# A change to a kernel

A Trainium2 kernel in raw Bass. Each change is traced through the code before it is run; then its result is given, and at the end why.

## The inputs

From the reference program:

~~~python
kernel_name = 'mk_adaln_ffn_d2_seqx_r4_87d449'
~~~

The reference program's inputs, by name, type and shape:

~~~text
x: float32 [64, 64, 1024]
cond_128: float32 [64, 128]
fside_S_0: float32 [64]
L0_cond_weight: float32 [64, 16, 9]
L0_cond_c_weight: float32 [64, 128]
L0_ffn_weight: float32 [1024, 1024]
L1_cond_W0: float32 [128, 128]
L1_cond_b0: float32 [128]
L1_cond_W1: float32 [128, 128]
L1_cond_b1: float32 [128]
L1_cond_W2: float32 [128, 8]
L1_cond_b2: float32 [8]
L1_cond_weight: float32 [8, 64, 64, 1]
L1_cond_bias_k: float32 [8, 64]
L1_ffn_W: float32 [1024, 1024]
L1_ffn_b: float32 [1024]
L1_ffn_A: float32 [1024, 32]
L1_ffn_Bmat: float32 [32, 1024]
L1_ffn_LiMEs: float32 [8, 32]
~~~

## The kernel

This version passes the check below. Parts that the changes do not touch are left out, as marked.

~~~python
from contextlib import ExitStack
import numpy as np
import concourse.bass as bass
from concourse import mybir
F32 = mybir.dt.float32
F16 = mybir.dt.float16
BF16 = mybir.dt.bfloat16
U32 = mybir.dt.uint32
I32 = mybir.dt.int32
ALU = mybir.AluOpType
ACT = mybir.ActivationFunctionType
AX = mybir.AxisListType
RMAX = bass.bass_isa.ReduceOp.absmax
P = 128
B, CH, L = 64, 64, 1024
GRP, CG = 4, 16
TAPS = 9
PH = 8
MB = L // PH
NT = B // 2
NL = L // P
HALF = L // 2
NK, HID = 8, 128
R, E = 32, 8
NTOK = B * CH
NANCH = NTOK // 2
NJ = NANCH // P
ZW = 64 + R + E
QMAX = 127.0
MAGIC = 12582912.0
EXPMASK = 0x7F800000
TOP = 13
def program(nc, x, cond, fside, w_conv, w_ctx, w_q, mlp_w0, mlp_b0, mlp_w1, mlp_b1, mlp_w2, mlp_b2,
            mix_w, mix_b, w_ffn, b_ffn, w_a, w_b, limes, out):
    ctx = ExitStack()
    with ctx:
        ctx.enter_context(nc.allow_non_contiguous_dma(reason="small weights"))
        def sb(name, shape, dt):
            return ctx.enter_context(nc.sbuf_tensor(name, shape, dt))
        sems = {}
        def sem(name):
            if name not in sems:
                sems[name] = ctx.enter_context(nc.semaphore(name))
            return sems[name]
# ... lines 45 to 49 left out
        x2_cols = stage[:, NTOK:NTOK + 2 * L].bitcast(F16).rearrange("p (s h c t) -> p s h c t", s=2, h=2, c=NL)
        xb = stage[:, NTOK + 2 * L:NTOK + 4 * L].rearrange("p (s l) -> p s l", s=2)
        wqT = sb("wqT", [P, PH, L], BF16)
        mixT = sb("mixT", [P, NT, P], F32)
        mixb_all = sb("mixb_all", [P, NT, P], F32)
        kw = mixb_all[0:NK, :, :].rearrange("k a t -> k (a t)").rearrange("k (o i) -> k o i", o=CH)
        x_in = sb("x_in", [P, 4, L], F32)
        x_blk = sb("x_blk", [P, 4, 2, PH, CG], F32)
        x_ph = sb("x_ph", [P, 2, GRP, MB + 1], F32)
        yb = sb("yb", [P, 8, MB], F32)
        yv = sb("yv", [P, 8, MB], F32)
        yq = sb("yq", [P, 8, MB], BF16)
        yqT = sb("yqT", [P, PH, P], BF16)
        f16 = sb("f16", [P, L], F16)
        x1 = sb("x1", [P, 2, L], F32)
        u = sb("u", [P, L], F32)
        wsc_b = sb("wsc_b", [P, L], F32)
        bias_b = sb("bias_b", [P, L], F32)
        ident = sb("ident", [P, P], F32)
# ... lines 69 to 97 left out
        z_w = sb("z_w", [P, NL, ZW], F16)
        scal = sb("scal", [P, 16], F32)
        rowmax = sb("rowmax", [P, 8], F32)
        chanmax = sb("chanmax", [8, CG], F32)
        chanmax_rep = sb("chanmax_rep", [8, PH, CG], F32)
        yscale = sb("yscale", [P, 8], F32)
        yinv = sb("yinv", [P, 8], F32)
        tok_junk = sb("tok_junk", [P, CG], F32)
        tok_scale = sb("tok_scale", [P, 4], F32)
        x1max = sb("x1max", [P, 1], F32)
        x1max_all = sb("x1max_all", [P, 1], F32)
        pool_turn = sb("pool_turn", [1, 2], F32)
        bound = sb("bound", [P, 2], F32)
        t_pair = sb("t_pair", [P, 4, 2], F32)
        t_all = sb("t_all", [P, NT, 2], F32)
        z_lo = sb("z_lo", [R + E, P], F32)
        limes_nat = sb("limes_nat", [E, R], F32)
        limesT = sb("limesT", [R, E], F32)
        b_rank = sb("b_rank", [R, L], F32)
# ... lines 117 to 127 left out
        ps = ctx.enter_context(nc.psum_tensor("ps", [P, 8 * 512], F32))
        def bank(n, k=1):
            return ps[:, n * 512:(n + k) * 512]
        ps_ph, ps_conv, ps_acc, ps_mix, ps_tr, ps_small = bank(0), bank(1, 2), bank(3, 2), bank(5), bank(6), bank(7)
        ps_trb = ps_tr.bitcast(BF16)
        x2_dram = nc.dram_tensor("x2_scratch", [NT, P, 2 * L], F16, kind="Internal").ap()
        xb_dram = nc.dram_tensor("xb_scratch", [NT, P, L], F32, kind="Internal").ap()
        def mix_bank(n, e):
            return bank(n)[e * CH:(e + 1) * CH, :].rearrange("p (o t) -> p o t", t=NT)
        def mix_block(n, e):
            return mixT[e * CH:(e + 1) * CH, :, e * CH + 16 * n:e * CH + 16 * n + 16].rearrange("p t o -> p o t")
        x_t = x.rearrange("(t b) c l -> t (b c) l", b=2)
        out_t = out.rearrange("(t b) c l -> t (b c) l", b=2)
        block = ctx.enter_context(nc.Block())
        def at(i, c, k=1, d=0):
            return i * (4 * k) + (k * c + d)
        def wait(eng, name, val):
            if not isinstance(val, int) or val > 0:
                eng.wait_ge(sem(name), val)
        def bodies(eng, body):
            for t in range(-1, 4):
                body(0, t, lambda o, t=t: 0 <= t + o < NT)
            n = NT // 4 - 2
            with eng.Fori(0, n) as i:
                for c in range(4, 8):
                    body(i, c, lambda o: True)
            for t in range(NT - 4, NT + 3):
                body(n, t - 4 * n, lambda o, t=t: 0 <= t + o < NT)
        @block.sync
        def _(sp):
            sp.dma_start(w_conv_nat[:, :, :], w_conv).then_inc(sem("conv_w_loaded"), 16)
            sp.dma_start(cond_nat[:, :], cond).then_inc(sem("cond_loaded"), 16)
            sp.dma_start(w_ctx_nat[:, :], w_ctx).then_inc(sem("cond_loaded"), 16)
            sp.dma_start(x_in[:, 0, :], x_t[0]).then_inc(sem("x_loaded0"), 16)
            for a in range(2):
                sp.dma_start(wq_nat.rearrange("p (a l) -> p a l", a=NL)[:, 4 * a:4 * a + 4, :],
                             w_q.rearrange("(a p) l -> p a l", p=P)[:, 4 * a:4 * a + 4, :]).then_inc(sem(f"wq_loaded{a}"), 16)
            for t in range(1, 4):
                sp.dma_start(x_in[:, t, :], x_t[t]).then_inc(sem(f"x_loaded{t}"), 16)
            sp.dma_start(w_nat, w_ffn.rearrange("(a p) l -> p a l", p=P)).then_inc(sem("w_loaded"), 16)
            sp.wait_ge(sem("conv_wT_ready"), 2)
            sp.wait_ge(sem("conv_w_zeroed"), 1)
            for p in range(PH):
                v = (p + 4) % PH
                sp.dma_start(conv_w[p * CG:(p + 1) * CG, :, v:v + TAPS, :], conv_wT[:, :, :, :]).then_inc(sem("conv_w_ready"), 16)
            def step(i, c, load=True, xb_out=True, x2_out=True):
                if load:
                    wait(sp, "x1_ready", at(i, c, 2, -6))
                    sp.dma_start(x_in[:, c % 4, :], x_t[at(i, c)]).then_inc(sem(f"x_loaded{c % 4}"), 16)
                if xb_out:
                    wait(sp, "xb_ready", at(i, c, 1, -3))
                    sp.dma_start(xb_dram[at(i, c, 1, -4)], xb[:, c % 2, :]).then_inc(sem(f"xb_saved{c % 2}"), 16)
                if x2_out:
                    wait(sp, "lo_ready", at(i, c, 2, -10))
                    sp.dma_start(x2_dram[at(i, c, 1, -6)],
                                 x2_cols[:, c % 2].rearrange("p h c t -> p (h c t)")).then_inc(sem(f"x2_saved{c % 2}"), 16)
            for c in range(4):
                step(1, c, x2_out=c >= 2)
            with sp.Fori(2, NT // 4) as i:
                for c in range(4):
                    step(i, c)
            for c in range(6):
                step(NT // 4, c, load=False, xb_out=c < 4)
            for s in range(2):
                sp.wait_ge(sem(f"x2_saved{s}"), 16 * (NT // 2))
                sp.wait_ge(sem(f"xb_saved{s}"), 16 * (NT // 2))
            def fetch(i, c):
                wait(sp, "h_ready", at(i, c, 1, -3))
                sp.dma_start(x2_in[:, c % 4].rearrange("p h c t -> p (h c t)"), x2_dram[at(i, c)]).then_inc(sem(f"x2_loaded{c % 4}"), 16)
                wait(sp, "out_ready", at(i, c, 2, -6))
                sp.dma_start(xb_in[:, c % 4, :], xb_dram[at(i, c)]).then_inc(sem(f"xb_loaded{c % 4}"), 16)
            for c in range(4):
                fetch(0, c)
            with sp.Fori(1, NT // 4) as i:
                for c in range(4):
                    fetch(i, c)
        @block.tensor
        def _(pe):
# ... lines 206 to 219 left out
            pe.wait_ge(sem("mlp_loaded"), 16 * 6)
            mm(ps_mix[:, 0:B], mw0[:, :], condT[:, :], start=True, stop=True).then_inc(sem("mlp_psum"), 1)
            pe.wait_ge(sem("h_act"), 1)
            mm(ps_mix[:, 64:64 + B], mw1[:, :], h0[:, :], start=True, stop=True).then_inc(sem("mlp_psum"), 1)
            pe.wait_ge(sem("h_act"), 2)
            mm(ps_mix[0:B, 128:128 + NK], h1[:, :], mw2[:, :], start=True, stop=True).then_inc(sem("mlp_psum"), 1)
            pe.wait_ge(sem("att_ready"), 1)
            tr(ps_mix[0:NK, 192:192 + B], att[:, :], ident[0:B, 0:B]).then_inc(sem("mlp_psum"), 1)
# ... lines 228 to 272 left out
            def phases(i, c, s):
                if s == 0:
                    wait(pe, "blk_ready", at(i, c, 1, 1))
                    wait(pe, "ph_ready", at(i, c, 4, 0))
                else:
                    wait(pe, "ph_ready", at(i, c, 4, 2))
                bk = ps_ph.rearrange("p (q m) -> p q m", q=4)
                for m in range(4):
                    last = tr(bk[:, :, m * 32:(m + 1) * 32], x_blk[:, m, s].rearrange("p e c -> p (e c)"), ident[:, :])
                last.then_inc(sem("ph_psum"), 1)
            def conv(i, c):
                wait(pe, "ph_ready", at(i, c, 4, 4))
                wait(pe, "yb_ready", at(i, c))
                for g in range(GRP):
                    o = ps_conv[:, g * 2 * MB:(g + 1) * 2 * MB]
                    w = conv_w[:, g].rearrange("p v c -> p (v c)")
                    xg = x_ph[:, g % 2, g // 2:GRP:2, :]
                    mm(o, w[:, P:2 * P], xg[:, :, 0:MB], start=True, stop=False)
                    last = mm(o, w[:, 0:P], xg[:, :, 1:MB + 1], start=False, stop=True)
                last.then_inc(sem("conv_ready"), 1)
            def max_rows(i, c):
                wait(pe, "rowmax_ready", at(i, c, 1, 1))
                wait(pe, "z_ready", at(i, c, 1, -2))
                tr(ps_small[0:8, 0:P], rowmax[:, :], ident[:, :]).then_inc(sem("rowmaxT_ready"), 1)
            def max_back(i, c):
                wait(pe, "chanmax_ready", at(i, c, 1, 1))
                mm(ps_small[:, 128:136], chanmax_rep[:, :, :].rearrange("p a c -> p (a c)"), ident[0:8, 0:8], start=True, stop=True)
                mm(ps_small[:, 144:144 + CG], set_rows[:, :], chanmax[:, :], start=True, stop=True).then_inc(sem("max_psum"), 1)
            def tokens_out(i, c):
                wait(pe, "yq_ready", at(i, c, 1, 1))
                for s in range(8):
                    last = tr(ps_trb[:, s * P:(s + 1) * P], yq[:, s, :], identb[:, :])
                last.then_inc(sem("yqT_psum"), 1)
            def int_product(i, c, h):
                wait(pe, "yqT_ready", at(i, c, 1, 1))
                wait(pe, "f_ready", at(i, c, 2, h - 1))
                for p in range(PH):
                    last = mm(ps_acc[:, h * HALF:(h + 1) * HALF], yqT[:, p, :], wqT[:, p, h * HALF:(h + 1) * HALF],
                              start=p == 0, stop=p == PH - 1)
                last.then_inc(sem("acc_ready"), 1)
            def mix(i, c, h):
                wait(pe, "x1_ready", at(i, c, 2, 1 + h))
                wait(pe, "u_ready", at(i, c, 2, h))
                for k in range(4):
                    ck = 4 * h + k
                    last = mm(ps_mix[:, k * P:(k + 1) * P], x1[:, c % 2, ck * P:(ck + 1) * P], mixT[:, at(i, c), :],
                              start=True, stop=True)
                last.then_inc(sem("mix_ready"), 1)
            def rank(i, c):
                wait(pe, "lo_ready", at(i, c, 2, 2))
                steps = at(i, c, 1, 3)
                wait(pe, "tok_scale_ready", min(steps, NT) if isinstance(steps, int) else steps)
                for k in range(NL):
                    mm(ps_small[0:ZW, 256:384], z_w[:, k, :], x2_cols[:, c % 2, 0, k, :], start=k == 0, stop=False, skip_group_check=True)
                for k in range(NL):
                    last = mm(ps_small[0:R + E, 256:384], z_w[:, k, 0:R + E], x2_cols[:, c % 2, 1, k, :],
                              start=False, stop=k == NL - 1, skip_group_check=True)
                last.then_inc(sem("z_psum"), 1)
            def body(i, c, on):
                if on(0):
                    conv(i, c)
                if on(-3):
                    rank(i, c - 3)
                if on(1):
                    phases(i, c + 1, 0)
                if on(0):
                    max_rows(i, c)
                if on(-2):
                    mix(i, c - 2, 0)
                if on(0):
                    max_back(i, c)
                if on(-1):
                    int_product(i, c - 1, 0)
                if on(-2):
                    mix(i, c - 2, 1)
                if on(1):
                    phases(i, c + 1, 1)
                if on(-1):
                    int_product(i, c - 1, 1)
                if on(0):
                    tokens_out(i, c)
            pe.wait_ge(sem("conv_w_ready"), 16 * PH)
            pe.wait_ge(sem("x_ph_zeroed"), 2)
            pe.wait_ge(sem("z_w_ready"), 1)
            bodies(pe, body)
            ps_h, ps_g = bank(0, 4), bank(4, 4)
            pe.wait_ge(sem("z_ready"), NT)
            anchors = zT.rearrange("p (j a e) -> p j a e", a=P, e=2)
            for j in range(NJ):
                mm(ps_g[:, j * E:(j + 1) * E], anchors[R:R + E, j, :, 1], ident[R:R + E, R:R + E], start=True, stop=True)
                last = mm(ps_g[:, 512 + j * E:512 + (j + 1) * E], anchors[0:R, j, :, 1], limesT[:, :], start=True, stop=True)
            last.then_inc(sem("logits_psum"), 1)
            def dense(i, c):
                wait(pe, f"x2_loaded{c % 4}", i * 16 + 16 * (c // 4 + 1))
                for h in range(2):
                    wait(pe, "out_ready", at(i, c, 2, h - 3))
                    o = ps_h[:, (c % 2) * L + h * HALF:(c % 2) * L + (h + 1) * HALF]
                    for k in range(NL):
                        for n, (a, w) in enumerate(((0, 0), (0, 1), (1, 0))):
                            mm(o, x2_in[:, c % 4, a, k, :], ffn_wT[:, w, k, h * HALF:(h + 1) * HALF],
                               start=k == 0 and n == 0, stop=False)
            def delta(i, c):
                wait(pe, "z_scaled_ready", at(i, c, 1, 1))
                for h in range(2):
                    o = ps_h[:, (c % 2) * L + h * HALF:(c % 2) * L + (h + 1) * HALF]
                    last = mm(o, z_scaled[:, c % 2, :], b_rank[:, h * HALF:(h + 1) * HALF], start=False, stop=True)
                last.then_inc(sem("h_ready"), 1)
# ... lines 380 to 387 left out
            for k in range(4):
                mm(ps_g[0:R, k * 512:(k + 1) * 512], limes_nat[:, :], gateT[:, k * 512:(k + 1) * 512],
                   start=True, stop=True).then_inc(sem("pmix_psum"), 1)
            delta(0, 0)
            delta(0, 1)
# ... lines 393 to 400 left out
        def _(act):
            A = nc.scalar.activation
# ... lines 403 to 416 left out
            A(conv_wT[:, :, 0:8, :].rearrange("p g k o -> p k g o"), ps_conv[0:CG, 0:512].rearrange("p (k g o) -> p k g o", k=8, g=GRP), ACT.Copy).then_inc(sem("conv_wT_ready"), 1)
            A(conv_wT[:, :, 8, :], ps_conv[0:CG, 512:576].rearrange("p (g o) -> p g o", g=GRP), ACT.Copy).then_inc(sem("conv_wT_ready"), 1)
            act.wait_ge(sem("condT_psum"), 1)
            A(condT[:, :], ps_small[:, 0:B], ACT.Copy).then_inc(sem("condT_ready"), 1)
            A(w_ctxT[:, :], ps_small[:, B:B + CH], ACT.Copy).then_inc(sem("w_ctxT_ready"), 1)
            act.wait_ge(sem("w_ctxT_ready"), 1)
            for g in range(GRP):
# ... lines 424 to 431 left out
            act.wait_ge(sem("mlp_psum"), 4)
            A(attT[:, :], ps_mix[0:NK, 192:192 + B], ACT.Copy).then_inc(sem("attT_ready"), 1)
            for o in range(NL + 1):
                if o < NL:
# ... lines 436 to 438 left out
                    A(yv[:, :, :].rearrange("p a b -> p (a b)"), wq_nat[:, o * L:(o + 1) * L], ACT.Identity,
                      scale=wq_inv[:, o:o + 1]).then_inc(sem("wq_scaled"), 1)
                if o >= 1:
                    act.wait_ge(sem("wqT_psum"), o)
                    bk = (ps_tr if (o - 1) % 2 == 0 else ps_ph).bitcast(BF16)
                    A(wqT[:, :, (o - 1) * P:o * P], bk.rearrange("p (e c) -> p e c", e=PH), ACT.Copy).then_inc(sem("wqT_ready"), 1)
            act.wait_ge(sem("wsc_psum"), 1)
            A(wsc_b[:, :], ps_acc, ACT.Copy).then_inc(sem("wsc_ready"), 1)
            for n in (1, 3):
                act.wait_ge(sem("mix_psum"), n + 1)
                for e in range(2):
                    A(mix_block(n, e), mix_bank(n, e), ACT.Copy).then_inc(sem("mixT_ready"), 1)
            act.wait_ge(sem("w_scale_ready"), 2)
            for c in range(NL):
                act.wait_ge(sem("wT_psum"), c + 1)
                bk = ps_conv if c % 2 == 0 else ps_acc
                A(ffn_wT[:, 0, c, :], bk, ACT.Copy, scale=scal[:, 2:3]).then_inc(sem("w_hi_ready"), 1)
            act.wait_ge(sem("limesT_psum"), 1)
            A(limesT[:, :], ps_small[0:R, 0:E], ACT.Copy).then_inc(sem("limesT_ready"), 1)
            def phase_rows(i, c, s):
                wait(act, "ph_psum", at(i, c, 2, s + 1))
                bk = ps_ph.rearrange("p (q m) -> p q m", q=4)
                A(x_ph[0:64, s, :, 0:MB], bk[0:64], ACT.Copy).then_inc(sem("ph_ready"), 1)
                A(x_ph[64:128, s, :, 1:MB + 1], bk[64:128], ACT.Copy).then_inc(sem("ph_ready"), 1)
            def scale_rows(i, c):
                wait(act, "yinv_ready", at(i, c, 1, 1))
                wait(act, "yq_ready", at(i, c))
                for s in range(8):
                    last = A(yv[:, s, :], yb[:, s, :], ACT.Copy, scale=yinv[:, s:s + 1])
                last.then_inc(sem("yv_ready"), 1)
            def tokens_sb(i, c):
                wait(act, "yqT_psum", at(i, c, 1, 1))
                A(yqT[:, :, :].rearrange("m p (s c) -> m s p c", s=8),
                  ps_trb.rearrange("m (s p c) -> m s p c", s=8, p=PH), ACT.Copy).then_inc(sem("yqT_ready"), 1)
            def high(i, c, h):
                wait(act, "u_ready", at(i, c, 2, 1 + h))
                if h == 0:
                    wait(act, "t_ready", at(i, c, 1, 1))
                    if not isinstance(i, int) or 4 * i + c >= 2:
                        wait(act, f"x2_saved{c % 2}", i * 32 + 16 * (c // 2))
                A(x2_cols[:, c % 2, 0, 4 * h:4 * h + 4, :].rearrange("p c t -> p (c t)"), u[:, h * HALF:(h + 1) * HALF],
                  ACT.Copy, scale=t_pair[:, c % 4, 0:1]).then_inc(sem("hi_ready"), 1)
            def rank_low(i, c):
                wait(act, "z_psum", at(i, c, 1, 1))
                A(z_lo[:, :], ps_small[64:ZW, 256:384], ACT.Copy, scale=t_pair[64:ZW, c % 4, 1:2]).then_inc(sem("z_lo_ready"), 1)
            def body(i, c, on):
                if on(-1):
                    tokens_sb(i, c - 1)
                if on(-3):
                    rank_low(i, c - 3)
                if on(1):
                    phase_rows(i, c + 1, 0)
                if on(-2):
                    high(i, c - 2, 0)
                if on(0):
                    scale_rows(i, c)
                if on(1):
                    phase_rows(i, c + 1, 1)
                if on(-2):
                    high(i, c - 2, 1)
            act.wait_ge(sem("x_ph_zeroed"), 2)
            act.wait_ge(sem("z_w_ready"), 1)
            bodies(act, body)
            act.wait_ge(sem("gate_in_ready"), 1)
            A(gate[:, 3], gate[:, 2], ACT.Exp).then_inc(sem("gate_exp_ready"), 1)
            act.wait_ge(sem("gate_in_ready"), 2)
            A(gate[:, 5], gate[:, 5], ACT.Exp, scale=-2.0).then_inc(sem("gate_exp_ready"), 1)
            act.wait_ge(sem("gateT_psum"), 1)
            for s in range(2):
                act.wait_ge(sem(f"x2_saved{s}"), 16 * (NT // 2))
            A(gateT[:, :], bank(4, 4)[0:E, :], ACT.Copy).then_inc(sem("gateT_ready"), 1)
            def store(i, c):
                wait(act, "out_ready", at(i, c, 2, 2))
                act.dma_start(out_t[at(i, c)], o_sb[:, c % 2, :]).then_inc(sem(f"out_saved{c % 2}"), 16)
# ... lines 513 to 515 left out
            for s in range(2):
                act.wait_ge(sem(f"out_saved{s}"), 16 * (NT // 2))
        @block.gpsimd
        def _(pool):
            g = nc.gpsimd
            g.memset(ident[:, :], 0.0).then_inc(sem("ident_zero"), 1)
            g.memset(identb[:, :], 0.0).then_inc(sem("ident_zero"), 1)
            g.memset(set_rows[:, :], 1.0).then_inc(sem("ident_zero"), 1)
            pool.wait_ge(sem("ident_zero"), 3)
            for m in (ident, identb):
                g.affine_select(out=m[:, :], in_=m[:, :], compare_op=ALU.not_equal, fill=1.0, base=0,
                                pattern=[[-1, P]], channel_multiplier=1).then_inc(sem("ident_ready"), 1)
            g.affine_select(out=set_rows[:, :], in_=set_rows[:, :], compare_op=ALU.is_ge, fill=0.0, base=0,
                            pattern=[[1, P]], channel_multiplier=-CG).then_inc(sem("set_rows_half"), 1)
            pool.wait_ge(sem("set_rows_half"), 1)
            g.affine_select(out=set_rows[:, :], in_=set_rows[:, :], compare_op=ALU.is_ge, fill=0.0, base=CG - 1,
                            pattern=[[-1, P]], channel_multiplier=CG).then_inc(sem("ident_ready"), 1)
            for e in range(2):
                g.memset(mixT[e * CH:(e + 1) * CH, :, (1 - e) * CH:(2 - e) * CH], 0.0).then_inc(sem("mixT_zeroed"), 1)
                pool.wait_ge(sem("mixT_zeroed"), e + 1)
            g.memset(conv_w[:, :, :, :], 0.0).then_inc(sem("conv_w_zeroed"), 1)
            pool.wait_ge(sem("conv_w_zeroed"), 1)
            g.memset(x_ph[0:64, :, :, MB:MB + 1], 0.0).then_inc(sem("x_ph_zeroed"), 1)
            pool.wait_ge(sem("x_ph_zeroed"), 1)
            g.memset(x_ph[64:128, :, :, 0:1], 0.0).then_inc(sem("x_ph_zeroed"), 1)
            pool.wait_ge(sem("x_ph_zeroed"), 2)
            pool.wait_ge(sem("w_max_ready"), 2)
            g.partition_all_reduce(scal[:, 8:10], scal[:, 0:2], P, RMAX).then_inc(sem("w_max_all"), 1)
            pool.wait_ge(sem("mix_max_ready"), 1)
            g.partition_all_reduce(scal[:, 10:11], scal[:, 6:7], P, RMAX).then_inc(sem("mix_max_all"), 1)
            def tile_max(i, c):
                wait(pool, "x1max_ready", at(i, c, 1, 1))
                wait(pool, "t_ready", at(i, c))
                g.tensor_tensor(pool_turn[:, 1:2], pool_turn[:, 0:1], pool_turn[:, 0:1], ALU.add)
                g.partition_all_reduce(x1max_all[:, :], x1max[:, :], P, RMAX).then_inc(sem("x1max_all_ready"), 1)
            def with_bias(i, c):
                wait(pool, "x1_ready", at(i, c, 2, 2))
                if not isinstance(i, int) or 4 * i + c >= 2:
                    wait(pool, f"xb_saved{c % 2}", i * 32 + 16 * (c // 2))
                g.tensor_tensor(xb[:, c % 2, :], x1[:, c % 2, :], bias_b[:, :], ALU.add).then_inc(sem("xb_ready"), 1)
            def add_layer0(i, c, h):
                wait(pool, "f_ready", at(i, c, 2, h + 1))
                if h == 0:
                    wait(pool, "mix_ready", at(i, c, 2, -2))
                    wait(pool, "x1max_ready", at(i, c, 1, -1))
                s = slice(h * HALF, (h + 1) * HALF)
                g.tensor_tensor(x1[:, c % 2, s], x_in[:, c % 4, s], f16[:, s], ALU.add).then_inc(sem("x1_ready"), 1)
            def body(i, c, on):
                if on(-2):
                    tile_max(i, c - 2)
                    with_bias(i, c - 2)
                if on(-1):
                    add_layer0(i, c - 1, 0)
                    add_layer0(i, c - 1, 1)
            g.memset(pool_turn[:, :], 0.0).then_inc(sem("pool_turn_ready"), 1)
            pool.wait_ge(sem("pool_turn_ready"), 1)
            pool.wait_ge(sem("bias_loaded"), 16)
            pool.wait_ge(sem("w_lo_ready"), NL)
            bodies(pool, body)
            pool.wait_ge(sem("gmax_ready"), 2)
            g.partition_all_reduce(gmx[:, 2:4], gmx[:, 0:2], P, RMAX).then_inc(sem("gmax_all"), 1)
        @block.vector
        def _(dve):
            v = nc.vector
            chain = [0]
            def link(ins):
                chain[0] += 1
                ins.then_inc(sem("vector_chain"), 1)
                dve.wait_ge(sem("vector_chain"), chain[0])
            dve.wait_ge(sem("ident_ready"), 3)
            v.tensor_reduce(chan_mask[:, :], ident[:, :].rearrange("p (s c) -> p c s", c=CG), AX.X, ALU.add).then_inc(sem("masks_ready"), 1)
            dve.wait_ge(sem("ctx_psum"), 1)
            dve.wait_ge(sem("fside_loaded"), 16 * PH)
            v.tensor_tensor(ybias[:, :, :].rearrange("p b g -> p g b"), ps_small[:, 128:128 + GRP * B].rearrange("p (g b) -> p g b", g=GRP),
                            fside_b[:, :].unsqueeze(2).to_broadcast([P, GRP, B]), ALU.add).then_inc(sem("ybias_ready"), 1)
            dve.wait_ge(sem("mlp_psum"), 3)
            v.tensor_tensor(att[:, :], ps_mix[0:B, 128:128 + NK], mb2_b[:, :], ALU.add).then_inc(sem("att_logits_ready"), 1)
            dve.wait_ge(sem("att_logits_ready"), 1)
            v.tensor_reduce(att_s[:, 0:1], att[:, :], AX.X, ALU.max, negate=True).then_inc(sem("att_logits_ready"), 1)
            dve.wait_ge(sem("att_exp_ready"), 1)
            link(v.tensor_reduce(att_s[:, 1:2], att_e[:, :], AX.X, ALU.add))
# ... lines 597 to 619 left out
            dve.wait_ge(sem("mixb_ready"), 8)
            v.tensor_reduce(scal[:, 6:7], mixT[:, :, :], AX.XY, ALU.max, apply_absolute_value=True).then_inc(sem("mix_max_ready"), 1)
            link(v.tensor_reduce(scal[:, 7:8], mixb_all[:, :, :], AX.XY, ALU.max, apply_absolute_value=True))
            dve.wait_ge(sem("w_loaded"), 16)
            v.tensor_reduce(scal[:, 0:1], stage[:, :], AX.X, ALU.max, apply_absolute_value=True).then_inc(sem("w_max_ready"), 1)
            dve.wait_ge(sem("a_loaded"), 16)
            v.tensor_reduce(scal[:, 1:2], a_nat[:, :, :], AX.XY, ALU.max, apply_absolute_value=True).then_inc(sem("w_max_ready"), 1)
            dve.wait_ge(sem("w_max_all"), 1)
            link(v.tensor_scalar(scal[:, 8:10], scal[:, 8:10], 1e-20, None, ALU.max))
# ... lines 629 to 648 left out
            link(v.tensor_scalar(scal[:, 11:12], scal[:, 10:11], float(CH), None, ALU.mult))
            link(v.tensor_scalar(scal[:, 12:13], scal[:, 7:8], 1e-20, None, ALU.add))
            def blocks(i, c):
                wait(dve, f"x_loaded{c % 4}", i * 16 + 16 * (c // 4 + 1))
                wait(dve, "ph_psum", at(i, c, 2, 0))
                for a in range(4):
                    last = v.transpose(x_blk[:, a].rearrange("p s e c -> p e s c"),
                                       x_in[:, c % 4, a * 256:(a + 1) * 256].rearrange("p (m e) -> p e m", e=PH))
                last.then_inc(sem("blk_ready"), 1)
            def tile_bound(i, c):
                wait(dve, "x1_ready", at(i, c, 2, 2))
                wait(dve, "x1max_all_ready", at(i, c))
                v.tensor_reduce(x1max[:, :], x1[:, c % 2, :], AX.X, ALU.max, apply_absolute_value=True).then_inc(sem("x1max_ready"), 1)
            def conv_bias(i, c):
                wait(dve, "conv_ready", at(i, c, 1, 1))
                wait(dve, "yv_ready", at(i, c))
                v.tensor_tensor(yb[:, :, :].rearrange("p (b g) m -> p b g m", b=2), ps_conv.rearrange("p (g b m) -> p b g m", g=GRP, b=2),
                                ybias[:, bass.ds(at(i, c, 2), 2), :].unsqueeze(3).to_broadcast([P, 2, GRP, MB]), ALU.add).then_inc(sem("yb_ready"), 1)
                wait(dve, "yb_ready", at(i, c, 1, 1))
                v.tensor_reduce(rowmax[:, :], yb[:, :, :], AX.X, ALU.max, apply_absolute_value=True).then_inc(sem("rowmax_ready"), 1)
            def tile_scale(i, c):
                wait(dve, "x1max_all_ready", at(i, c, 1, 1))
                v.tensor_scalar(bound[:, 0:1], x1max_all[:, :], scal[:, 11:12], scal[:, 12:13], ALU.mult, ALU.add).then_inc(sem("bound_ready"), 1)
                wait(dve, "bound_ready", at(i, c, 2, 1))
                v.tensor_scalar(bound[:, 1:2].bitcast(U32), bound[:, 0:1].bitcast(U32), EXPMASK, None, ALU.bitwise_and).then_inc(sem("bound_ready"), 1)
                wait(dve, "bound_ready", at(i, c, 2, 2))
                v.tensor_scalar(t_pair[:, c % 4, 0:1].bitcast(I32), bound[:, 1:2].bitcast(I32), -1.0, float((254 + TOP) << 23), ALU.mult, ALU.add).then_inc(sem("t_half"), 1)
                v.tensor_scalar(t_pair[:, c % 4, 1:2].bitcast(I32), bound[:, 1:2].bitcast(I32), float(-(TOP << 23)), None, ALU.add).then_inc(sem("t_half"), 1)
                wait(dve, "t_half", at(i, c, 2, 2))
                v.tensor_copy(t_all[:, at(i, c), :], t_pair[:, c % 4, :]).then_inc(sem("t_ready"), 1)
            def rank_out(i, c):
                wait(dve, "z_lo_ready", at(i, c, 1, 1))
                v.scalar_tensor_tensor(zT[0:R + E, bass.ds(at(i, c, P), P)], ps_small[0:R + E, 256:384], t_pair[0:R + E, c % 4, 1:2],
                                       z_lo[:, :], ALU.mult, ALU.add).then_inc(sem("z_ready"), 1)
            def chan_max(i, c):
                wait(dve, "rowmaxT_ready", at(i, c, 1, 1))
                v.tensor_reduce(chanmax[:, :], ps_small[0:8, 0:P].rearrange("p (a c) -> p c a", a=PH), AX.X, ALU.max).then_inc(sem("chanmax_half"), 1)
                wait(dve, "chanmax_half", at(i, c, 1, 1))
                v.tensor_copy(chanmax_rep[:, :, :], chanmax[:, :].unsqueeze(1).to_broadcast([8, PH, CG])).then_inc(sem("chanmax_ready"), 1)
            def scales(i, c):
                wait(dve, "max_psum", at(i, c, 1, 1))
                v.tensor_scalar(yscale[:, :], ps_small[:, 128:136], 1.0 / QMAX, 1e-30, ALU.mult, ALU.max).then_inc(sem("yscale_ready"), 1)
                v.tensor_tensor_reduce(tok_junk[:, :], ps_small[:, 144:144 + CG], chan_mask[:, :], scale=1.0 / QMAX, scalar=0.0,
                                       op0=ALU.mult, op1=ALU.add, accum_out=tok_scale[:, c % 4:c % 4 + 1]).then_inc(sem("tok_scale_ready"), 1)
                wait(dve, "yscale_ready", at(i, c, 1, 1))
                wait(dve, "yv_ready", at(i, c))
                v.reciprocal(yinv[:, :], yscale[:, :]).then_inc(sem("yinv_ready"), 1)
            def mixed(i, c, h):
                wait(dve, "mix_ready", at(i, c, 2, h + 1))
                wait(dve, "hi_ready", at(i, c, 2, h - 1))
                v.tensor_tensor(u[:, h * HALF:(h + 1) * HALF].rearrange("p (k t) -> p k t", k=4),
                                ps_mix.rearrange("p (k t) -> p k t", k=4),
                                mixb_all[:, bass.ds(at(i, c), 1), :].to_broadcast([P, 4, P]), ALU.add).then_inc(sem("u_ready"), 1)
            def low(i, c, h):
                wait(dve, "hi_ready", at(i, c, 2, h + 1))
                v.scalar_tensor_tensor(x2_cols[:, c % 2, 1, 4 * h:4 * h + 4, :].rearrange("p k t -> p (k t)"), u[:, h * HALF:(h + 1) * HALF],
                                       t_pair[:, c % 4, 0:1], x2_cols[:, c % 2, 0, 4 * h:4 * h + 4, :].rearrange("p k t -> p (k t)"),
                                       ALU.mult, ALU.subtract).then_inc(sem("lo_ready"), 1)
            def layer0(i, c, h):
                wait(dve, "acc_ready", at(i, c, 2, h + 1))
                wait(dve, "tok_scale_ready", at(i, c, 1, 1))
                wait(dve, "x1_ready", at(i, c, 2, h - 1))
                s = slice(h * HALF, (h + 1) * HALF)
                v.scalar_tensor_tensor(f16[:, s], ps_acc[:, s], tok_scale[:, c % 4:c % 4 + 1], wsc_b[:, s], ALU.mult, ALU.mult).then_inc(sem("f_ready"), 1)
            def rounded(i, c):
                wait(dve, "yv_ready", at(i, c, 1, 1))
                wait(dve, "yqT_psum", at(i, c))
                v.tensor_scalar(yq[:, :, :].rearrange("p s m -> p (s m)"), yv[:, :, :].rearrange("p s m -> p (s m)"), MAGIC, -MAGIC,
                                ALU.add, ALU.add).then_inc(sem("yq_ready"), 1)
            def body(i, c, on):
                if on(1):
                    blocks(i, c + 1)
                if on(-2):
                    tile_bound(i, c - 2)
                if on(0):
                    conv_bias(i, c)
                if on(-2):
                    tile_scale(i, c - 2)
                if on(-3):
                    rank_out(i, c - 3)
                if on(0):
                    chan_max(i, c)
                if on(-2):
                    mixed(i, c - 2, 0)
                if on(0):
                    scales(i, c)
                if on(-2):
                    low(i, c - 2, 0)
                if on(-1):
                    layer0(i, c - 1, 0)
                if on(0):
                    rounded(i, c)
                if on(-2):
                    mixed(i, c - 2, 1)
                if on(-1):
                    layer0(i, c - 1, 1)
                if on(-2):
                    low(i, c - 2, 1)
            bodies(dve, body)
            ps_g = bank(4, 4)
            dve.wait_ge(sem("logits_psum"), 1)
            h_log, d_log, lg, ex, pr, mk, wt, gt = (gate[:, n] for n in range(8))
            flat = lambda a: a.rearrange("p j e -> p (j e)")
            link(v.tensor_scalar(flat(h_log), ps_g[:, 0:NJ * E], scal[:, 4:5], None, ALU.mult))
            link(v.tensor_tensor(h_log, h_log, bias_b[:, 0:E].unsqueeze(1).to_broadcast([P, NJ, E]), ALU.add))
            v.tensor_scalar(flat(d_log), ps_g[:, 512:512 + NJ * E], scal[:, 5:6], None, ALU.mult).then_inc(sem("logits_read"), 1)
            v.tensor_reduce(gmx[:, 0:1], h_log, AX.XY, ALU.max, apply_absolute_value=True).then_inc(sem("gmax_ready"), 1)
            dve.wait_ge(sem("logits_read"), 1)
            v.tensor_reduce(gmx[:, 1:2], d_log, AX.XY, ALU.max, apply_absolute_value=True).then_inc(sem("gmax_ready"), 1)
            dve.wait_ge(sem("gmax_all"), 1)
            link(v.tensor_scalar(gmx[:, 4:6], gmx[:, 2:4], 1e-6, None, ALU.max))
# ... lines 760 to 786 left out
            def rank_cols(i, c):
                wait(dve, "h_ready", at(i, c, 1, -1))
                v.tensor_scalar(z_scaled[:, c % 2, :], zT[0:R, bass.ds(at(i, c, P), P)], t_all[0:R, at(i, c), 0:1], None,
                                ALU.mult).then_inc(sem("z_scaled_ready"), 1)
            def finish(i, c):
                wait(dve, "h_ready", at(i, c, 1, 1))
                wait(dve, f"xb_loaded{c % 4}", i * 16 + 16 * (c // 4 + 1))
                if not isinstance(i, int) or 4 * i + c >= 2:
                    wait(dve, f"out_saved{c % 2}", i * 32 + 16 * (c // 2))
                for h in range(2):
                    s = slice(h * HALF, (h + 1) * HALF)
                    v.scalar_tensor_tensor(o_sb[:, c % 2, s], bank(2 * (c % 2) + h), unscale[:, bass.ds(at(i, c), 1)], xb_in[:, c % 4, s],
                                           ALU.mult, ALU.add).then_inc(sem("out_ready"), 1)
# ... lines 800 to 815 left out
_INS = ['x', 'cond_128', 'fside_S_0', 'L0_cond_weight', 'L0_cond_c_weight', 'L0_ffn_weight', 'L1_cond_W0', 'L1_cond_b0',
        'L1_cond_W1', 'L1_cond_b1', 'L1_cond_W2', 'L1_cond_b2', 'L1_cond_weight', 'L1_cond_bias_k', 'L1_ffn_W', 'L1_ffn_b',
        'L1_ffn_A', 'L1_ffn_Bmat', 'L1_ffn_LiMEs']
def kernel(**inputs):
# ... lines 820 to 825 left out
    for name in _INS:
        a = _np.ascontiguousarray(inputs[name])
        arrays[f"in_{name}"] = a
        args.append(nc.dram_tensor(f"in_{name}", a.shape, _mybir.dt.from_np(a.dtype), kind="ExternalInput").ap())
    args.append(nc.dram_tensor("out", (B, CH, L), F32, kind="ExternalOutput").ap())
# ... lines 831 to 834 left out
~~~

## The check

Each version is built for the chip and then run in the instruction-level simulator with its race detector on. The run must end, and the outputs must be finite and agree with the reference within bounds. A version can fail by a data race, a semaphore race, a deadlock, NaN or inf, wrong values, a read of memory that it has not written, or a refusal by the build. The simulator fills memory that was never written with NaN and refuses most reads of bytes that still belong to an earlier tile. The race detector takes semaphore waits and drains, with what follows from them, as order. Queue order serves between TensorE's matmuls and transposes, except in the row-tile case below; on another engine it does not order a compute instruction's write after an earlier compute instruction's read, whatever the distance. It also counts as data races, when nothing orders them, two engines on one PSUM bank and 32-partition quadrant, reads included; two matmuls from different row tiles of one tiling mode into one bank and quadrant; and two Pool instructions in which different Q7 cores both read or both write the same 16 partitions, the cores being counted from each operand's start partition. A wait on an engine's compute instruction covers its earlier compute instructions. Most reads of SBUF or PSUM bytes last written under another tensor's name are refused, padding included.

## Change 1, to the kernel above

~~~diff
--- before.py
+++ after.py
@@ -56,7 +56,7 @@
         x_in = sb("x_in", [P, 4, L], F32)
         x_blk = sb("x_blk", [P, 4, 2, PH, CG], F32)
         x_ph = sb("x_ph", [P, 2, GRP, MB + 1], F32)
-        yb = sb("yb", [P, 8, MB], F32)
+        yb = sb("yb", [P, 2, 8, MB], F32)
         yv = sb("yv", [P, 8, MB], F32)
         yq = sb("yq", [P, 8, MB], BF16)
         yqT = sb("yqT", [P, PH, P], BF16)
@@ -104,6 +104,7 @@
         yinv = sb("yinv", [P, 8], F32)
         tok_junk = sb("tok_junk", [P, CG], F32)
         tok_scale = sb("tok_scale", [P, 4], F32)
+        abs_junk = sb("abs_junk", [P, L], BF16)
         x1max = sb("x1max", [P, 1], F32)
         x1max_all = sb("x1max_all", [P, 1], F32)
         pool_turn = sb("pool_turn", [1, 2], F32)
@@ -145,13 +146,14 @@
             if not isinstance(val, int) or val > 0:
                 eng.wait_ge(sem(name), val)
         def bodies(eng, body):
-            for t in range(-1, 4):
+            first = 5
+            n = (NT - 1 - first) // 4
+            for t in range(-1, first):
                 body(0, t, lambda o, t=t: 0 <= t + o < NT)
-            n = NT // 4 - 2
             with eng.Fori(0, n) as i:
-                for c in range(4, 8):
+                for c in range(first, first + 4):
                     body(i, c, lambda o: True)
-            for t in range(NT - 4, NT + 3):
+            for t in range(first + 4 * n, NT + 4):
                 body(n, t - 4 * n, lambda o, t=t: 0 <= t + o < NT)
         @block.sync
         def _(sp):
@@ -174,19 +176,19 @@
                 if load:
                     wait(sp, "x1_ready", at(i, c, 2, -6))
                     sp.dma_start(x_in[:, c % 4, :], x_t[at(i, c)]).then_inc(sem(f"x_loaded{c % 4}"), 16)
+                if x2_out:
+                    wait(sp, "lo_ready", at(i, c, 2, -8))
+                    sp.dma_start(x2_dram[at(i, c, 1, -5)],
+                                 x2_cols[:, (c + 1) % 2].rearrange("p h c t -> p (h c t)")).then_inc(sem(f"x2_saved{(c + 1) % 2}"), 16)
                 if xb_out:
                     wait(sp, "xb_ready", at(i, c, 1, -3))
                     sp.dma_start(xb_dram[at(i, c, 1, -4)], xb[:, c % 2, :]).then_inc(sem(f"xb_saved{c % 2}"), 16)
-                if x2_out:
-                    wait(sp, "lo_ready", at(i, c, 2, -10))
-                    sp.dma_start(x2_dram[at(i, c, 1, -6)],
-                                 x2_cols[:, c % 2].rearrange("p h c t -> p (h c t)")).then_inc(sem(f"x2_saved{c % 2}"), 16)
             for c in range(4):
-                step(1, c, x2_out=c >= 2)
+                step(1, c, x2_out=c >= 1)
             with sp.Fori(2, NT // 4) as i:
                 for c in range(4):
                     step(i, c)
-            for c in range(6):
+            for c in range(5):
                 step(NT // 4, c, load=False, xb_out=c < 4)
             for s in range(2):
                 sp.wait_ge(sem(f"x2_saved{s}"), 16 * (NT // 2))
@@ -292,7 +294,7 @@
                 last.then_inc(sem("conv_ready"), 1)
             def max_rows(i, c):
                 wait(pe, "rowmax_ready", at(i, c, 1, 1))
-                wait(pe, "z_ready", at(i, c, 1, -2))
+                wait(pe, "z_ready", at(i, c, 1, -3))
                 tr(ps_small[0:8, 0:P], rowmax[:, :], ident[:, :]).then_inc(sem("rowmaxT_ready"), 1)
             def max_back(i, c):
                 wait(pe, "chanmax_ready", at(i, c, 1, 1))
@@ -320,8 +322,9 @@
                 last.then_inc(sem("mix_ready"), 1)
             def rank(i, c):
                 wait(pe, "lo_ready", at(i, c, 2, 2))
-                steps = at(i, c, 1, 3)
+                steps = at(i, c, 1, 4)
                 wait(pe, "tok_scale_ready", min(steps, NT) if isinstance(steps, int) else steps)
+                wait(pe, "z_ready", at(i, c))
                 for k in range(NL):
                     mm(ps_small[0:ZW, 256:384], z_w[:, k, :], x2_cols[:, c % 2, 0, k, :], start=k == 0, stop=False, skip_group_check=True)
                 for k in range(NL):
@@ -329,28 +332,28 @@
                               start=False, stop=k == NL - 1, skip_group_check=True)
                 last.then_inc(sem("z_psum"), 1)
             def body(i, c, on):
+                if on(-3):
+                    mix(i, c - 3, 0)
+                if on(-1):
+                    max_rows(i, c - 1)
                 if on(0):
                     conv(i, c)
+                if on(-1):
+                    max_back(i, c - 1)
                 if on(-3):
-                    rank(i, c - 3)
+                    mix(i, c - 3, 1)
+                if on(-2):
+                    int_product(i, c - 2, 0)
+                if on(-4):
+                    rank(i, c - 4)
                 if on(1):
                     phases(i, c + 1, 0)
-                if on(0):
-                    max_rows(i, c)
                 if on(-2):
-                    mix(i, c - 2, 0)
-                if on(0):
-                    max_back(i, c)
-                if on(-1):
-                    int_product(i, c - 1, 0)
-                if on(-2):
-                    mix(i, c - 2, 1)
+                    int_product(i, c - 2, 1)
                 if on(1):
                     phases(i, c + 1, 1)
                 if on(-1):
-                    int_product(i, c - 1, 1)
-                if on(0):
-                    tokens_out(i, c)
+                    tokens_out(i, c - 1)
             pe.wait_ge(sem("conv_w_ready"), 16 * PH)
             pe.wait_ge(sem("x_ph_zeroed"), 2)
             pe.wait_ge(sem("z_w_ready"), 1)
@@ -464,7 +467,7 @@
                 wait(act, "yinv_ready", at(i, c, 1, 1))
                 wait(act, "yq_ready", at(i, c))
                 for s in range(8):
-                    last = A(yv[:, s, :], yb[:, s, :], ACT.Copy, scale=yinv[:, s:s + 1])
+                    last = A(yv[:, s, :], yb[:, c % 2, s, :], ACT.Copy, scale=yinv[:, s:s + 1])
                 last.then_inc(sem("yv_ready"), 1)
             def tokens_sb(i, c):
                 wait(act, "yqT_psum", at(i, c, 1, 1))
@@ -476,26 +479,33 @@
                     wait(act, "t_ready", at(i, c, 1, 1))
                     if not isinstance(i, int) or 4 * i + c >= 2:
                         wait(act, f"x2_saved{c % 2}", i * 32 + 16 * (c // 2))
+                    wait(act, "z_psum", at(i, c, 1, -1))
                 A(x2_cols[:, c % 2, 0, 4 * h:4 * h + 4, :].rearrange("p c t -> p (c t)"), u[:, h * HALF:(h + 1) * HALF],
                   ACT.Copy, scale=t_pair[:, c % 4, 0:1]).then_inc(sem("hi_ready"), 1)
             def rank_low(i, c):
                 wait(act, "z_psum", at(i, c, 1, 1))
+                wait(act, "z_ready", at(i, c))
                 A(z_lo[:, :], ps_small[64:ZW, 256:384], ACT.Copy, scale=t_pair[64:ZW, c % 4, 1:2]).then_inc(sem("z_lo_ready"), 1)
+            def row_sums(i, c):
+                wait(act, "x1_ready", at(i, c, 2, 2))
+                wait(act, "x1max_all_ready", at(i, c))
+                A(abs_junk[:, :], x1[:, c % 2, :], ACT.Abs, accum_out=x1max[:, :]).then_inc(sem("x1max_ready"), 1)
             def body(i, c, on):
+                if on(-3):
+                    row_sums(i, c - 3)
+                if on(-2):
+                    tokens_sb(i, c - 2)
+                if on(-3):
+                    high(i, c - 3, 0)
                 if on(-1):
-                    tokens_sb(i, c - 1)
+                    scale_rows(i, c - 1)
                 if on(-3):
-                    rank_low(i, c - 3)
+                    high(i, c - 3, 1)
+                if on(-4):
+                    rank_low(i, c - 4)
                 if on(1):
                     phase_rows(i, c + 1, 0)
-                if on(-2):
-                    high(i, c - 2, 0)
-                if on(0):
-                    scale_rows(i, c)
-                if on(1):
                     phase_rows(i, c + 1, 1)
-                if on(-2):
-                    high(i, c - 2, 1)
             act.wait_ge(sem("x_ph_zeroed"), 2)
             act.wait_ge(sem("z_w_ready"), 1)
             bodies(act, body)
@@ -561,12 +571,12 @@
                 s = slice(h * HALF, (h + 1) * HALF)
                 g.tensor_tensor(x1[:, c % 2, s], x_in[:, c % 4, s], f16[:, s], ALU.add).then_inc(sem("x1_ready"), 1)
             def body(i, c, on):
+                if on(-3):
+                    tile_max(i, c - 3)
+                    with_bias(i, c - 3)
                 if on(-2):
-                    tile_max(i, c - 2)
-                    with_bias(i, c - 2)
-                if on(-1):
-                    add_layer0(i, c - 1, 0)
-                    add_layer0(i, c - 1, 1)
+                    add_layer0(i, c - 2, 0)
+                    add_layer0(i, c - 2, 1)
             g.memset(pool_turn[:, :], 0.0).then_inc(sem("pool_turn_ready"), 1)
             pool.wait_ge(sem("pool_turn_ready"), 1)
             pool.wait_ge(sem("bias_loaded"), 16)
@@ -655,17 +665,14 @@
                     last = v.transpose(x_blk[:, a].rearrange("p s e c -> p e s c"),
                                        x_in[:, c % 4, a * 256:(a + 1) * 256].rearrange("p (m e) -> p e m", e=PH))
                 last.then_inc(sem("blk_ready"), 1)
-            def tile_bound(i, c):
-                wait(dve, "x1_ready", at(i, c, 2, 2))
-                wait(dve, "x1max_all_ready", at(i, c))
-                v.tensor_reduce(x1max[:, :], x1[:, c % 2, :], AX.X, ALU.max, apply_absolute_value=True).then_inc(sem("x1max_ready"), 1)
             def conv_bias(i, c):
                 wait(dve, "conv_ready", at(i, c, 1, 1))
-                wait(dve, "yv_ready", at(i, c))
-                v.tensor_tensor(yb[:, :, :].rearrange("p (b g) m -> p b g m", b=2), ps_conv.rearrange("p (g b m) -> p b g m", g=GRP, b=2),
+                wait(dve, "yv_ready", at(i, c, 1, -1))
+                v.tensor_tensor(yb[:, c % 2].rearrange("p (b g) m -> p b g m", b=2), ps_conv.rearrange("p (g b m) -> p b g m", g=GRP, b=2),
                                 ybias[:, bass.ds(at(i, c, 2), 2), :].unsqueeze(3).to_broadcast([P, 2, GRP, MB]), ALU.add).then_inc(sem("yb_ready"), 1)
+            def row_max(i, c):
                 wait(dve, "yb_ready", at(i, c, 1, 1))
-                v.tensor_reduce(rowmax[:, :], yb[:, :, :], AX.X, ALU.max, apply_absolute_value=True).then_inc(sem("rowmax_ready"), 1)
+                v.tensor_reduce(rowmax[:, :], yb[:, c % 2], AX.X, ALU.max, apply_absolute_value=True).then_inc(sem("rowmax_ready"), 1)
             def tile_scale(i, c):
                 wait(dve, "x1max_all_ready", at(i, c, 1, 1))
                 v.tensor_scalar(bound[:, 0:1], x1max_all[:, :], scal[:, 11:12], scal[:, 12:13], ALU.mult, ALU.add).then_inc(sem("bound_ready"), 1)
@@ -716,34 +723,32 @@
                 v.tensor_scalar(yq[:, :, :].rearrange("p s m -> p (s m)"), yv[:, :, :].rearrange("p s m -> p (s m)"), MAGIC, -MAGIC,
                                 ALU.add, ALU.add).then_inc(sem("yq_ready"), 1)
             def body(i, c, on):
+                if on(-1):
+                    chan_max(i, c - 1)
+                if on(-3):
+                    tile_scale(i, c - 3)
+                    mixed(i, c - 3, 0)
+                    low(i, c - 3, 0)
+                if on(-1):
+                    scales(i, c - 1)
+                if on(0):
+                    conv_bias(i, c)
+                if on(-3):
+                    mixed(i, c - 3, 1)
                 if on(1):
                     blocks(i, c + 1)
                 if on(-2):
-                    tile_bound(i, c - 2)
+                    layer0(i, c - 2, 0)
+                if on(-1):
+                    rounded(i, c - 1)
+                if on(-3):
+                    low(i, c - 3, 1)
+                if on(-4):
+                    rank_out(i, c - 4)
                 if on(0):
-                    conv_bias(i, c)
+                    row_max(i, c)
                 if on(-2):
-                    tile_scale(i, c - 2)
-                if on(-3):
-                    rank_out(i, c - 3)
-                if on(0):
-                    chan_max(i, c)
-                if on(-2):
-                    mixed(i, c - 2, 0)
-                if on(0):
-                    scales(i, c)
-                if on(-2):
-                    low(i, c - 2, 0)
-                if on(-1):
-                    layer0(i, c - 1, 0)
-                if on(0):
-                    rounded(i, c)
-                if on(-2):
-                    mixed(i, c - 2, 1)
-                if on(-1):
-                    layer0(i, c - 1, 1)
-                if on(-2):
-                    low(i, c - 2, 1)
+                    layer0(i, c - 2, 1)
             bodies(dve, body)
             ps_g = bank(4, 4)
             dve.wait_ge(sem("logits_psum"), 1)
~~~

### Trace

1. Hunks in order.
 - `yb` becomes `[P, 2, 8, MB]` (4 KiB more per partition). `abs_junk`, BF16 `[P, L]`, is new (2 KiB).
 - `bodies` uses `first = 5`, a new `n`, and a tail to `NT + 4`.
 - SP `step`: the x2 store moves ahead of the xb store and goes from tile t-6 to t-5, with buffer and semaphore `(c + 1) % 2`. The end ranges change.
 - PE: `max_rows` waits `z_ready` -3, `rank` waits `tok_scale_ready` +4 and `z_ready`, and the body is reordered with most stages one trip later.
 - ACT: `yb[:, c % 2]`, a `z_psum` wait in `high`, a `z_ready` wait in `rank_low`, a new `row_sums`, and a reordered body.
 - Pool: both stages are one trip later.
 - DVE: `tile_bound` goes, `row_max` is split off, `conv_bias` waits `yv_ready` -1, and the body is reordered.

2. Do the trips cover each tile? NT = 32, so n = 26 // 4 = 6. The prologue runs t = -1..4, the loop 4i+c = 5..28, and the tail 29..35 with i = 6, c = 5..11. Offset -4 first holds at t = 4 and ends at tile 31 at t = 35. In the loop, t+1 is at most 29 and t-4 at least 1, so the constant True is right. Slots `c % 2` and `c % 4` agree with t because i steps by four. Covered exactly.

3. SP. Step t = 4 has no x2 store. At t = 5, `x2_dram[at(i, c, 1, -5)]` is tile 0 from buffer 6 % 2 = 0, after `lo_ready` 2·5-8 = 2. The last steps 32..36 store tiles 27..31; xb covers 28..31. Each x2 semaphore gets 16 stores, as the final waits need. `high` of tile k needs 16·(k//2), which is the store of tile k-2. Counts agree.

4. `yb`. `conv_bias(t)` overwrites the slot of tile t-2 after `yv_ready` t-1, meaning `scale_rows(t-2)` has completed. DVE's own `row_max(t-2)` also read that slot, and queue order does not serve there. `rowmax_ready` goes through PE to `chan_max(t-2)`, which waits `rowmaxT_ready`, so the read is ordered. `rowmax` itself is rewritten by `row_max(t)` after `chan_max(t-1)` waited for the PE read.

5. Bank 7, the place most changed. In trip t the accessors are `max_rows(t-1)`, `chan_max(t-1)`, `max_back(t-1)`, `scales(t-1)`, `rank(t-4)`, `rank_low(t-4)`, `rank_out(t-4)`.
 - `max_rows(t-1)` waits `z_ready` t-4, so `rank_out(t-5)` and, through `z_lo_ready`, `rank_low(t-5)` are done. `rowmax_ready` t follows `scales(t-2)` on DVE.
 - `max_back` waits `chanmax_ready`.
 - `rank(t-4)` waits `tok_scale_ready` (t-4)+4 = t, the second PSUM read of `scales(t-1)`, which covers the first. At t = 33..35 `min(steps, NT)` gives 32, reachable.
 - `rank_low` follows `z_psum`; `rank_out` follows `z_lo_ready`.
 The bank is serialised.

6. Other banks.
 - Bank 6: `tokens_out(k)` follows `int_product(k-1, 0)`, which waited `yqT_ready` k, so the ACT read of k-1 is done.
 - Bank 5: `mix` waits the previous half's `u_ready`.
 - Banks 3 and 4: `f_ready` 2k+h-1 is `layer0(k-1, h)`.
 - Banks 1 and 2: `conv(t)` waits `yb_ready` t.
 - Bank 0: the `ph_ready` counts are 4t and 4t+2.
 None is left without a wait.

7. `x2_cols` and `u`. Does `high(k)` overwrite before `rank(k-2)` has read? The added `z_psum` k-1 means tiles 0..k-2 have been ranked, and `x2_saved` covers the DMA. `low(k)` follows through `hi_ready`. For `u` half 0, `low(k-1, 0)` lies before `mixed(k-1, 1)`, whose `u_ready` 2k releases `mix(k, 0)`. For half 1, `mix(k, 1)` waits `mixed(k, 0)`, which is later on DVE than `low(k-1, 1)`. This also holds in the tail, where `chan_max` is absent.

8. `x1` and `x1max`. `row_sums(k)` waits `x1_ready` 2k+2 and `x1max_all_ready` k, so Pool has read the previous `x1max` and the previous `abs_junk` write is ordered too. `add_layer0(k)` waits `x1max_ready` k-1, now incremented by ACT, covering the `row_sums(k-2)` read, and `mix_ready` 2k-2 for PE. Pool's own `with_bias(k-2)` read precedes `add_layer0(k-1)`, whose `x1_ready` feeds `row_sums(k-1)`, whose `x1max_ready` `tile_max(k-1)` waits for before `add_layer0(k)`. Ordered.

9. Remaining slots. `t_pair` slot k%4 was last read by `rank_out(k-4)` in trip k; `tile_scale(k)` runs in trip k+3 after its own `bound_ready` waits, which cover it. `yqT`: `tokens_sb(k)` waits `yqT_psum` k+1, and PE issued `int_product(k-1, 1)` before that transpose. `z_lo`: the added `z_ready` k covers `rank_out(k-1)`. `f16`, `yq`, `yv` and `yinv` keep exact counts.

10. Deadlock, trip t.
 - PE starts `mix(t-3, 0)` on trip t-1 values, then `max_rows`, `conv`, `max_back`.
 - ACT starts with `row_sums(t-3)`; Pool's `tile_max` follows; DVE passes `chan_max`, `tile_scale`, `mixed(0)`; ACT's `high(0)` lets `low(0)` go; then `scales(t-1)` needs `max_back`, already reachable.
 - `scale_rows` releases `rounded`. `mix(t-3, 1)` needs only `mixed(0)`. `int_product(t-2, 0)` needs `tokens_sb(t-2)`, early on ACT.
 - `rank(t-4)` needs `scales(t-1)`, then `rank_low`, `rank_out`.
 - `phases(t+1, 0)` needs `blocks(t+1)`, whose DVE predecessors are free. `int_product(t-2, 1)` needs `layer0(t-3, 1)` of the previous trip. `phases(t+1, 1)` needs `phase_rows(t+1, 0)`, and `tokens_out(t-1)` needs `rounded`.
 - SP's load of t+1 needs `x1` of tile t-3 and the xb store of tile t-4, both from trip t-1.
 No cycle.

11. Values. `row_sums` gives the sum of |x1|, not the maximum. Is the bound still safe? The sum is at least the maximum, so `bound` grows and FP16 cannot overflow. It is larger by perhaps 2^8. Scale and inverse come from the same `bound`, as powers of two. If |u|·t falls to about 2^-1..2^-4, `hi` leaves about 2^-13..2^-16 and `lo` holds that to the FP16 subnormal step 2^-24, so relative error stays near 2^-21 or better. The Trainium skill's activation-table page says the accumulator adds the fp32 results along the free dimension, so BF16 `abs_junk` costs nothing, and its ScalarE page lists abs in every set. Scalar operands and the `[P,1]` F32 accumulator are ordinary.

12. After the loops, PE waits `z_ready` 32. `rank_out(31)` is DVE's last loop read, and `rank_low(31)` ACT's last, so banks 0..7 are free. Left-out lines may name `yb` or decide SBUF room; growth is 6 KiB and the total cannot be formed.

13. Weighing: no unordered pair, count mismatch or cycle was found. The riskiest new access is `rank` writing bank 7 near `scales`, closed by `steps = at(i, c, 1, 4)` with `z_ready`. The looser scale is the residual numerical risk, and hidden uses of `yb` or space the residual build risk. The forecast is that the version passes.

Verdict before the run: it passes the check (chance of passing: 84 in 100).

### Result

The version passed the check.

## Why change 1 passed

A near version failed with a data race:

~~~text
PsumBankConflict: PSUM bank conflict (core 0): PE WRITE(ps) and the earlier DVE READ(ps) both use PSUM bank 7, partitions 0-31, and nothing orders them: the earlier instruction is DVE instruction #875 and engine PE is only synchronized with DVE instructions through #874.
[cut]
~~~

From that version to this one:

~~~diff
--- before.py
+++ after.py
@@ -325,4 +325,5 @@
                 steps = at(i, c, 1, 4)
                 wait(pe, "tok_scale_ready", min(steps, NT) if isinstance(steps, int) else steps)
+                wait(pe, "z_ready", at(i, c))
                 for k in range(NL):
                     mm(ps_small[0:ZW, 256:384], z_w[:, k, :], x2_cols[:, c % 2, 0, k, :], start=k == 0, stop=False, skip_group_check=True)
~~~

The change could most easily have broken at bank 7 in the drain trips. `rank(k)` writes `ps_small[0:ZW, 256:384]` over columns that `rank_out(k-1)` reads. Through trip 32 the order comes free: `max_rows(t-1)` runs first and waits `z_ready` t-4, which is k. After that `max_rows` stops. In trips 33 and 34 `mix(t-3, 1)` still waits for `mixed(t-3, 0)`, which is later on DVE than the previous `rank_out`.

In trip 35 neither runs. `rank(31)` then waits `lo_ready` 64, met by `low(31, 1)`, while `tok_scale_ready` is capped at 32. `rank_out(30)` comes directly after `low(31, 1)` on DVE, so only `wait(pe, "z_ready", at(i, c))`, with value 31, orders it. The near version lacks that line. Its message, synchronized through #874 with an unordered DVE read #875 in bank 7, fits `low(31, 1)` and `rank_out(30)`; the pair is likely, since the message does not name it.

The deciding rule is the check's, and the PSUM page agrees: two engines on one bank and quadrant need an order, reads included.

In the kernel before the change, `rank` ran ahead of `mix` and `rank_out` ran before `low(c - 2, 1)`, so the `lo_ready` wait covered the preceding `rank_out`.

On a chip. No chip run of this version is shown, and a pass in the simulator leaves that open.

The trace in hindsight. Step 5 decided the bank 7 question, and step 13 named the right access and `z_ready`. Step 5 was incomplete: its support for `rank_out(t-5)` was "`max_rows(t-1)` waits `z_ready` t-4", and `max_rows` last runs in trip 32. The trips 33 to 35 were checked only for whether 32 was reachable, so the wait that matters in trip 35, `z_ready` 31, was not traced to `rank_out(30)`.

The "perhaps 2^8" growth in step 11 was a guess; the pass settles that the looser scale stays within bounds on the test's inputs. It also settles the build and space doubt of step 12, which rested on left-out lines.

To carry over. When a software pipeline's stages are shifted or reordered, recheck each shared PSUM bank in the drain trips, where stages whose waits gave an order in the steady trips no longer run.
